# Edge-mask building on the Vector engine in pairs of source groups, with its semaphore counts and the AT refresh ordering

A Trainium2 kernel in raw Bass, reviewed for correctness before it was run.

## The reference

~~~python
import numpy as np
import jax
import jax.numpy as jnp
def _softmax(x, axis=-1):
    return jax.nn.softmax(x, axis=axis)
def _gelu(x):
    return jax.nn.gelu(x, approximate=True)
def _silu(x):
    return jax.nn.silu(x)
def _sigmoid(x):
    return jax.nn.sigmoid(x)
def _layernorm(x, axis=-1, eps=1e-5):
    m = jnp.mean(x, axis=axis, keepdims=True)
    v = jnp.var(x, axis=axis, keepdims=True)
    return (x - m) / jnp.sqrt(v + eps)
def _scatter_add(tgt, idx, src, axis=0):
    return tgt.at[idx].add(src)
def _segment_sum(src, seg, n):
    return jax.ops.segment_sum(src, seg, n)
kernel_name = 'mk_adj_resnorm_d1_adj_256_2992c4'
def setup_inputs(seed: int = 0):
    np.random.seed(seed)
    _w = jnp.asarray
    def _rec_inputs():
        import jax
        import jax.numpy as jnp
        _gk = jax.random.key(seed)
        x = -0.000929 + 1 * jax.random.normal(jax.random.fold_in(_gk, 1), (8192, 256), jnp.float32)
        _a = jax.random.bernoulli(jax.random.fold_in(_gk, 2), 0.000976562, (8192, 8192))
        _a = jnp.logical_or(_a, jnp.swapaxes(_a, -1, -2))
        _a = jnp.logical_or(_a, jnp.eye(8192, dtype=bool))
        adj = _a.astype(jnp.int32)
        return x, adj
    x, adj = _rec_inputs()
    def _L0_gnn_setup():
        import jax, jax.numpy as jnp
        import numpy as np
        N = 4096
        IN_F = 256
        OUT_F = 64
        HEADS = 4
        NEG_SLOPE = 0.2
        key = jax.random.key(seed)
        k1, k2, k3, k4 = jax.random.split(key, 4)
        x = jax.random.normal(k1, (N, IN_F), dtype=jnp.float32)
        W = jax.random.normal(k2, (HEADS, IN_F, OUT_F), dtype=jnp.float32) * (1.0 / np.sqrt(IN_F))
        a = jax.random.normal(k3, (HEADS, 2 * OUT_F), dtype=jnp.float32) * (1.0 / np.sqrt(2 * OUT_F))
        adj_matrix = jax.random.randint(k4, (N, N), 0, 2, dtype=jnp.int32)
        return {'x': x, 'W': W, 'a': a, 'adj_matrix': adj_matrix}
    _L0_gnn_all = _L0_gnn_setup()
    _L0_gnn_in = {k: v for k, v in _L0_gnn_all.items() if k in ('W', 'a', )}
    del _L0_gnn_all
    return {
        "x": x,
        "adj": adj,
        "L0_gnn_W": _L0_gnn_in["W"],
        "L0_gnn_a": _L0_gnn_in["a"],
    }
def reference(x, adj, L0_gnn_W, L0_gnn_a):
    import jax
    import jax.numpy as jnp
    def _L0_gnn_ref(x, W, a, adj_matrix):
        import jax, jax.numpy as jnp
        import numpy as np
        N = 4096
        IN_F = 256
        OUT_F = 64
        HEADS = 4
        NEG_SLOPE = 0.2
        heads, in_f, out_f = W.shape
        n = x.shape[0]
        xt = jnp.einsum('ni,hio->hno', x, W)
        src = jnp.einsum('hnf,hf->hn', xt, a[:, :out_f])
        dst = jnp.einsum('hnf,hf->hn', xt, a[:, out_f:])
        e = jax.nn.leaky_relu(src[:, :, None] + dst[:, None, :], NEG_SLOPE)
        mask = (adj_matrix > 0)[None, :, :]
        e = jnp.where(mask, e, -jnp.inf)
        attention = jax.nn.softmax(e, axis=2)
        h_prime = jnp.einsum('hij,hjf->hif', attention, xt)
        return h_prime.transpose(1, 0, 2).reshape(n, heads * out_f)
    x = _layernorm(x + _L0_gnn_ref(x, L0_gnn_W, L0_gnn_a, adj), axis=-1)
    return x
_drawn_inputs = setup_inputs
def setup_inputs(seed=0):
    import zlib
    import numpy as np
    out = dict(_drawn_inputs(seed))
    spreads = {}
    factors = {}
    for name, (base, spread) in spreads.items():
        noise = np.random.default_rng([zlib.crc32(name.encode()), seed]).standard_normal(out[name].shape)
        drawn = base * np.exp(spread * noise) if base else spread * noise
        out[name] = jnp.asarray(drawn.astype(out[name].dtype))
    for name, factor in factors.items():
        out[name] = (out[name] * factor).astype(out[name].dtype)
    return out
~~~

## The kernel before

This version passed the check below.

Parts that the change does not touch are left out, as marked.

~~~python
import concourse.bass as bass
from concourse import mybir
from contextlib import ExitStack
def gat_residual_norm(nc: bass.Bass, x: bass.AP, adj: bass.AP, W: bass.AP, a: bass.AP, out: bass.AP):
    fp32 = mybir.dt.float32
    fp16 = mybir.dt.float16
    fp8 = mybir.dt.float8e5
    fp8e4 = mybir.dt.float8e4
    u32 = mybir.dt.uint32
    i32 = mybir.dt.int32
    i8 = mybir.dt.int8
    u8 = mybir.dt.uint8
    ALU = mybir.AluOpType
    ACT = mybir.ActivationFunctionType
    AX = mybir.AxisListType
    RMAX = bass.bass_isa.ReduceOp.max
    P = 128
    N, F = x.shape
    H, _, O = W.shape
    B = 4
    T = 8
    CW = B * P
    RW = T * P
    NG = N // CW
    NC = N // RW
    NP = NC * H
    R = N // P
    KF = F // P
    VO = O + 1
    HV = 4 * VO
    SV = B * HV
    WX = F + P // 4
    NQ = NG // 4
    NB = 4
    NX = 8
    NS = 2
    UN = 2 * NG
    HALF = NG // 2
    SLOPE = 0.2
    EPS = 1e-5
    LOW = 2.0 ** 14
    EDGE = (0x40404040, 0x04040404)
    assert N % RW == 0 and F == KF * P and H == 4 and H * O == F and NG % NB == 0
    ctx = ExitStack()
    with ctx:
        def sb(name, shape, dt):
            return ctx.enter_context(nc.sbuf_tensor(name, shape, dt))
        def sem(name):
            return ctx.enter_context(nc.semaphore(name))
        AT = sb("AT", [P, NG, B, 2, P], u32)
# ... lines 51 to 56 left out
        M = sb("M", [P, H], fp32)
# ... lines 58 to 67 left out
        def words(start, n):
            return big[:, start:start + n]
        sgn = words(0, 4096).bitcast(i8).rearrange("p (n b i) -> p n b i", n=NB, b=B)
        srow = words(4096, 2048).rearrange("p (n i) -> p n i", n=2)
        neg = words(6144, 4096).bitcast(fp8).rearrange("p (n b i) -> p n b i", n=NB, b=B)
        VR = 10240
        Vr = words(VR, 8320).bitcast(fp16)
        u = words(18560, 1040).rearrange("p (q v) -> p q v", v=VO)
        y = [words(start, 2048).rearrange("p (t f) -> p t f", t=T) for start in (19600, 21648)]
        XW = B * F
# ... lines 78 to 84 left out
        e1 = dM
        late = AT[:, HALF:NG].rearrange("p g b s i -> p (g b s i)").bitcast(fp32)
        xg = [late[:, n * XW:(n + 1) * XW].rearrange("p (b f) -> p b f", b=B) for n in range(NX)]
        UW = B * H * VO
        U1, U2 = [[late[:, n * UW:(n + 1) * UW].rearrange("p (h b v) -> p h b v", b=B, h=H) for n in ns] for ns in ((0, 1), (2, 3))]
        acc = ctx.enter_context(nc.psum_tensor("acc", [P, 6, 512], fp32))
        tp = ctx.enter_context(nc.psum_tensor("tp", [P, 2, 512], fp32))
        s_dram = nc.dram_tensor("s_rows", [H, N], fp32, kind="Internal").ap()
        v_dram = nc.dram_tensor("v_parts", [H, NG, P, SV], fp16, kind="Internal").ap()
# ... lines 94 to 122 left out
        tp_done = sem("tp_done")
        at_done = sem("at_done")
        row_in = [sem("row_in0"), sem("row_in1")]
        cmp_done = sem("cmp_done")
        sgn_done = sem("sgn_done")
        pos_done = sem("pos_done")
        neg_done = sem("neg_done")
        sums_done = sem("sums_done")
        part_done = sem("part_done")
        low_done = sem("low_done")
        u_done = sem("u_done")
        wden_done = sem("wden_done")
        den_done = sem("den_done")
        rden_done = sem("rden_done")
        share_done = sem("share_done")
        wu_done = sem("wu_done")
        half_added = sem("half_added")
        added = sem("added")
        res_in = [sem("res_in0"), sem("res_in1")]
        stats_done = sem("stats_done")
        mv_done = sem("mv_done")
        pow_done = sem("pow_done")
        shift_done = sem("shift_done")
        norm_done = sem("norm_done")
        out_done = sem("out_done")
        norm_last = sem("norm_last")
        eps_added = sem("eps_added")
        out_last = sem("out_last")
        pe_passed = sem("pe_passed")
        pool_passed = sem("pool_passed")
        dve_passed = sem("dve_passed")
        block = ctx.enter_context(nc.Block())
        adj_v = adj.rearrange("(c p t) (g w) -> c g p t w", p=P, t=B, w=CW)
        x_v = x.rearrange("(g b p) f -> g p b f", p=P, b=B)
        res_v = x.rearrange("(c t p) f -> c p t f", p=P, t=T)
        out_v = out.rearrange("(c t p) f -> c p t f", p=P, t=T)
        s_v = s_dram.rearrange("h (c w) -> h c w", w=RW)
        sgnu = sgn.bitcast(u8)
        pos = sgn.bitcast(fp8)
        natw = [nat[:, n].rearrange("p w t -> p (w t)").bitcast(fp32) for n in range(2)]
        dflat = d_all[:, :, :].rearrange("p r h -> p (r h)")
        pair = tp[:, :, :].rearrange("p n i -> p (n i)")
        def word(t, n):
            return t[:, n].rearrange("p b i -> p (b i)").bitcast(u32)
        def edges(g):
            return AT[:, g].rearrange("p b s i -> p (b s i)")
        def xt_of(n):
            return acc[:, 2 * n:2 * n + 2, :].rearrange("p k n -> p (k n)").rearrange("p (b h o) -> p h b o", b=B, h=H)
        def e_row(e, g):
            return e[:, g * B:(g + 1) * B, :].rearrange("p b h -> p h b")
        def e_of(e, g):
            return e_row(e, g).unsqueeze(3).broadcast_to([P, H, B, O])
        def V_part(n, part):
            return Vst[n].rearrange("p h b v -> p (h b) v")[:, :, part * VO:(part + 1) * VO]
        def rows_of(U):
            return U.rearrange("p h b v -> p (h b) v")
        def slot(t, cd):
            q = t * 2 + cd
            return (q // 3, (q % 3) * 2 * VO) if q < 12 else (q // 2 - 2, (q % 2) * 2 * VO)
        PARTS = ((0, 6), (6, 12), (12, 16))
        PART_OF_ROWS = (0, 0, 0, 1, 1, 1, 2, 2)
        ROWS_OF_PART = (slice(0, 3), slice(3, 6), slice(6, 8))
        def acc_part(part, half):
            q0, q1 = PARTS[part]
            n = (q1 - q0) // 2
            v = acc[:, 2 * part:2 * part + 2, 0:n * 2 * VO].rearrange("p k (s n) -> p k s n", s=n)
            return v[:, :, :, half * VO:(half + 1) * VO]
        def u_part(part):
            q0, q1 = PARTS[part]
            return u[:, q0:q1, :].rearrange("p (k s) v -> p k s v", k=2)
        AHEAD = 2
        def made_at(first, s):
            if not first:
                return [s // 2] if s % 2 == 1 else []
            if s < NG:
                return [k - UN for k in range(NG, UN) if AHEAD + 1 + (k - NG) * 2 // 3 == s]
            return [k for k in range(UN) if k * 3 // 2 == s - NG]
        EARLY = 3
        def made_with(g):
            return [g + EARLY] if g + EARLY < NG else []
        def stage(g):
            return (g + 2) % 3
# ... lines 205 to 208 left out
        SIGNS_WITH = {9: 0, 11: 1, 13: 2, 15: 3}
        def turned_at(first, s):
            if first:
                return [k + i for k in made_at(True, s) for i in (-1, 0) if k % 2 == 1]
            return [s // 2 - 1, s // 2] if s % 4 == 3 else []
        def kept_at(first, after_first, s):
            if first:
                return [(s - NG) // 3 - 1] if s > NG and (s - NG) % 3 == 0 else [HALF * 2 - 1] if s == H * NG - 1 else []
            if s == 2:
                return [] if after_first else [-1]
            return [(s - 6) // 4] if s % 4 == 2 else []
        def scalar_blocks(g, first=False, last=False):
            if first:
                return B - 1 if g % 4 == 3 else B
            return B - g % 2 if not last else B if g == 0 else B - 1
        def compared(g, h, first, last):
            if first:
                return (g + 1) // 2 if h == 0 else HALF + (h - 1) * NQ + (g + 1) // 4
            return h * (NG - 1) + g if last else h * HALF + (g + 1) // 2
        def compared_ahead(c):
            return (c - 1) * H * HALF + HALF + (H - 1) * NQ
        def measured_at(s, last):
            if last:
                return [2 * (s - 12), 2 * (s - 12) + 1] if 12 <= s < NG else []
            steps = (13, 15, NG + 3, NG + 5, NG + 13, NG + 15, 2 * NG + 3, 2 * NG + 5)
            return [steps.index(s)] if s in steps else []
        def normalised_at(s, last):
            if last:
                steps = (NG + 8, NG + 13, 2 * NG + 3, 2 * NG + 8, 2 * NG + 13, 3 * NG + 3, 3 * NG + 8, 3 * NG + 13)
            else:
                steps = (3 * NG + 3, 3 * NG + 7, 3 * NG + 11, 3 * NG + 15, 4 * NG + 3, 4 * NG + 7, 4 * NG + 11, 4 * NG + 15)
            return [steps.index(s)] if s in steps else []
        def sums4():
            return u.rearrange("p (t c) v -> p t c v", c=2)
        @block.sync
        def _(sp):
# ... lines 245 to 264 left out
            for g in range(NG):
# ... lines 266 to 275 left out
                for q in range(NG):
                    if q < 11 and last_x_under(q) == g:
                        sp.wait_ge(proj_done, g + 1)
                        sp.wait_ge(*staged(q))
                        load_V(0, q)
            sp.wait_ge(*staged(NG - 3))
            for q in range(11, NG):
                sp.wait_ge(*staged(NG - 2 if q < NG - 1 else NG - 1))
                load_V(0, q)
            def chunk(c, first=False, more=2):
                for h in range(H):
                    for g in range(NG):
                        s = h * NG + g
                        z = s - 2
                        if not (first and z < 0) and not (more == 0 and h == H - 1 and g >= 2):
                            sp.wait_ge(sums_done, 4 * NG * c + z + 5)
                            load_V((z // NG + 1) % H, z % NG)
                        if g == 3 and h < H - 1:
                            load_rows(c, h + 1)
                        if g == 3 and h == H - 1 and more:
                            load_rows(c + 1, 0)
                        for k in made_at(first, s):
                            ahead = (k + 4) // UN + 1
                            if ahead <= more:
                                load(c + ahead, (k + 4) % UN)
            chunk(0, first=True)
            for c in range(1, NC - 2):
                chunk(c)
            chunk(NC - 2, more=1)
            chunk(NC - 1, more=0)
            for part in range(3):
                if part < 2:
                    sp.wait_ge(norm_done, T * (NC - 1) + ROWS_OF_PART[part].stop)
                else:
                    sp.wait_ge(norm_last, 1)
                sp.dma_start(out_v[NC - 1][:, ROWS_OF_PART[part]], y[(NC - 1) % 2][:, ROWS_OF_PART[part]]).then_inc(out_last, 16)
            sp.wait_ge(out_last, 48)
        @block.gpsimd
        def _(pool):
# ... lines 315 to 345 left out
            pool.wait_ge(ab_done, 1)
            pool.wait_ge(neg_done, 14 + 4)
            load_res(0, 0)
            load_res(1, 1)
# ... lines 350 to 379 left out
        def _(act):
# ... lines 381 to 385 left out
            def keep_first(k):
                act.wait_ge(tp_done, k + 3)
                nc.scalar.activation(AT[:, k // 2, :, k % 2, :].bitcast(fp32), tp[:, k % 2, :].rearrange("p (b i) -> p b i", b=B),
                                     ACT.Copy).then_inc(at_done, 1)
            for g in range(NG):
                act.wait_ge(xTp_done, g + 1)
                nc.scalar.activation(xT[g].rearrange("p k b q -> p (k b q)"),
                                     acc[:, g % 2 * 2:g % 2 * 2 + 2, :].rearrange("p k n -> p (k n)"), ACT.Copy).then_inc(xT_done, 1)
                if g > 3 and g % 4 == 3:
                    store_s(g // 4 - 1)
            store_s(NQ - 1)
# ... lines 397 to 404 left out
            def sign(g, h, b):
                r = (g * B + b) * H + h
                return nc.scalar.activation(sgn[:, g % NB, b, :], srow[:, h % 2, :], ACT.Sign,
                                            bias=dflat[:, r:r + 1], scale=-1.0)
            for g in range(NG):
# ... lines 410 to 424 left out
                if g in SIGNS_WITH:
# ... lines 426 to 429 left out
                    for b in range(scalar_blocks(z)):
                        ins = sign(z, 0, b)
                    ins.then_inc(sgn_done, 1)
            def low(p, part):
                if part < 2:
                    act.wait_ge(part_done, 2 * p + part + 1)
                else:
                    act.wait_ge(sums_done, (p + 1) * NG + 4)
                if p == 0 and part == 0:
                    act.wait_ge(*staged(NG - 2))
                if part == 0:
                    act.wait_ge(added, p + 1)
                nc.scalar.activation(u_part(part), acc_part(part, 1), ACT.Copy, scale=1.0 / LOW).then_inc(low_done, 1)
            def normalise(c, n, ts):
                if ts:
                    act.wait_ge(shift_done, 2 * c + 2)
                for t in ts:
                    nc.scalar.activation(y[n][:, t, :], y[n][:, t, :], ACT.Identity, bias=shift[:, t:t + 1],
                                         scale=rstd[:, t:t + 1]).then_inc(norm_done, 1)
            def chunk(c, n, first=False, second=False, last=False):
                for h in range(H):
                    p = c * H + h
                    act.wait_ge(row_in[h % 2], 32 * c + 16 * (h // 2 + 1))
                    for g in range(len(SIGNS_WITH) if first and h == 0 else 0, NG):
                        if first and h == 0:
                            for k in made_at(True, g - 4):
                                keep_first(UN + k)
                        act.wait_ge(sums_done, p * NG + g + 1)
                        blocks = scalar_blocks(g, first and h > 0, last)
                        for b in range(blocks):
                            ins = sign(g, h, b)
                            if b == blocks - 1:
                                ins.then_inc(sgn_done, 1)
                            if g == 2 and b < 3 and not (first and h == 0):
                                low(p - 1, b)
                        if not first and not second:
                            normalise(c - 2, n, normalised_at(H * NG + h * NG + g, False))
                        if not first:
                            normalise(c - 1, 1 - n, normalised_at(h * NG + g, last))
                    if first and h == 0:
                        for z in range(NG - 4, NG):
                            for k in made_at(True, z):
# ... lines 472 to 474 left out
            for c in range(2, NC - 1):
                chunk(c, c % 2)
            chunk(NC - 1, 1, last=True)
            for part in range(3):
                low(NP - 1, part)
# ... lines 480 to 482 left out
                    nc.scalar.activation(y[(NC - 1) % 2][:, t, :], y[(NC - 1) % 2][:, t, :], ACT.Identity, bias=shift[:, t:t + 1],
                                         scale=rstd[:, t:t + 1]).then_inc(norm_done, 1)
        @block.vector
        def _(dve):
            dve.sem_inc(conv_done, 4)
            dve.sem_inc(sums_done, 4)
            dve.sem_inc(neg_done, 4)
            dve.sem_inc(u_done, 3)
            dve.sem_inc(added, 1)
            dve.sem_inc(at_done, 2)
            dve.sem_inc(tp_done, 2)
            dve.wait_ge(w_in, 16 * KF)
            dve.wait_ge(a_in, 16)
            nc.vector.memset(Wx[:, :, F + 2 * H:WX], 0.0).then_inc(wx_done, 1)
            wv = Wx[:, :, 0:F].rearrange("p k (h o) -> p k h o", h=H)
            for n in range(2):
                for k in range(KF):
                    if n and k == 0:
                        dve.wait_ge(wx_done, 2)
                    nc.vector.tensor_tensor(out=prod[:, k], in0=wv[:, k], in1=aB[:, :, n * O:(n + 1) * O],
                                            op=ALU.mult).then_inc(prod_done, 1)
                dve.wait_ge(prod_done, KF * (n + 1))
                nc.vector.tensor_reduce(Wx[:, :, F + n * H:F + (n + 1) * H], prod, AX.X, ALU.add).then_inc(wx_done, 1)
            def convert(k, u, plane):
                dve.wait_ge(raw_in[u % 4], 16 * (k // 4) + 16)
                dve.wait_ge(tp_done, k + 1)
                dve.sem_inc(dve_passed, 1)
                to = nat[:, u % 2].rearrange("p (z w) t -> p z t w", z=2)
                of = raw[:, u % 4].rearrange("p t (z w) -> p z t w", z=2)
                if plane == 0:
                    nc.vector.tensor_scalar(to.bitcast(fp8e4), of, 0.0, 1.0, ALU.is_gt, ALU.add, saturate=False).then_inc(conv_done, 1)
                else:
                    nc.vector.tensor_scalar(to, of, 0.0, 59.0, ALU.is_gt, ALU.add).then_inc(conv_done, 1)
            def keep_pair(k, j, plane, n, g):
                dve.wait_ge(tp_done, k + 4)
                z = (g - j) % NG
                dve.wait_ge(pos_done if z == 0 else neg_done, n + 1 if z == 0 else n - z + 5)
                nc.vector.scalar_tensor_tensor(out=edges(j), in0=edges(j), scalar=EDGE[plane], in1=pair.bitcast(u32),
                                               op0=ALU.bitwise_and, op1=ALU.bitwise_or).then_inc(at_done, 2)
            def by_nodes(q):
                dve.wait_ge(sdT_done, q + 1)
                of = acc[:, 5, :].rearrange("p (b z n) -> p z b n", b=B, z=4)
                nc.vector.tensor_copy(s_all[:, q * 4 * B:(q + 1) * 4 * B, :].rearrange("p (z b) h -> p z b h", b=B),
                                      of[:, :, :, 0:H]).then_inc(s_kept, 1)
                nc.vector.tensor_copy(d_all[:, q * 4 * B:(q + 1) * 4 * B, :].rearrange("p (z b) h -> p z b h", b=B),
                                      of[:, :, :, H:2 * H]).then_inc(s_kept, 1)
            for q in range(NQ):
                dve.wait_ge(thin_done, 4 * q + 4)
                if q >= NS:
                    dve.wait_ge(s_out[q % NS], 64 * (q // NS))
                    dve.wait_ge(sdT_done, q - NS + 1)
                nc.vector.tensor_copy(sd[q % NS], acc[:, 4, :]).then_inc(sd_done, 1)
                if q:
                    by_nodes(q - 1)
            convert(0, 0, 0)
            by_nodes(NQ - 1)
            dve.wait_ge(s_kept, 2 * NQ)
            nc.vector.tensor_reduce(mx[:, :], d_all[:, :, :].rearrange("p r h -> p h r"), AX.X, ALU.max).then_inc(mx_done, 1)
            convert(1, 1, 0)
            dve.wait_ge(M_done, 1)
            Mb = M[:, :].unsqueeze(1).broadcast_to([P, R, H])
            nc.vector.tensor_tensor(out=dM, in0=d_all[:, :, :], in1=Mb, op=ALU.subtract).then_inc(exp_in, 1)
            nc.vector.tensor_tensor(out=tM, in0=s_all, in1=Mb, op=ALU.add).then_inc(exp_in, 1)
            dve.wait_ge(exp_in, 2)
            nc.vector.tensor_scalar(dflat, dflat, -1.0, None, ALU.mult).then_inc(nd_done, 1)
            nc.vector.tensor_scalar(tN, tM, 1.0 - SLOPE, 0.0, ALU.mult, ALU.min).then_inc(exp_in, 1)
            nc.vector.tensor_scalar(tP, tM, SLOPE - 1.0, 0.0, ALU.mult, ALU.min).then_inc(exp_in, 1)
            convert(2, 2, 0)
            dve.wait_ge(exp_done, 2)
            nc.vector.tensor_scalar(e1, e1, LOW, None, ALU.mult).then_inc(scaled, 1)
            nc.vector.tensor_scalar(e2, e2, LOW, None, ALU.mult).then_inc(scaled, 1)
            dve.wait_ge(scaled, 2)
            def table(g):
                n = g % 2
                dve.wait_ge(proj_done, g + 1)
                if g > 1:
                    dve.wait_ge(lo_done, g - 1)
                nc.vector.tensor_tensor(out=U1[n][:, :, :, 0:O], in0=xt_of(n), in1=e_of(e1, g), op=ALU.mult).then_inc(U_done, 1)
                nc.vector.tensor_tensor(out=U2[n][:, :, :, 0:O], in0=xt_of(n), in1=e_of(e2, g), op=ALU.mult).then_inc(U_done, 1)
            def lows(g):
                n, z = g % 2, stage(g)
                dve.wait_ge(hi_done, 2 * g + 2)
                nc.vector.scalar_tensor_tensor(out=V_part(z, 1), in0=V_part(z, 0), scalar=-LOW, in1=rows_of(U1[n]),
                                               op0=ALU.mult, op1=ALU.add)
                nc.vector.scalar_tensor_tensor(out=V_part(z, 3), in0=V_part(z, 2), scalar=-LOW, in1=rows_of(U2[n]),
                                               op0=ALU.mult, op1=ALU.add).then_inc(lo_done, 1)
            def compares(n, g, h, blocks):
                dve.wait_ge(sums_done, n + 1)
                for b in range(blocks, B):
                    r = (g * B + b) * H + h
                    ins = nc.vector.tensor_scalar(sgnu[:, g % NB, b, :], srow[:, h % 2, :], dflat[:, r:r + 1], 255.0,
                                                  ALU.is_gt, ALU.mult)
                ins.then_inc(cmp_done, 1)
            def masks_of(n, g, plane, cmps, kept):
                dve.wait_ge(at_done, kept)
                dve.wait_ge(cmp_done, cmps)
                dve.wait_ge(sgn_done, n + 1)
                nc.vector.scalar_tensor_tensor(out=word(sgn, g % NB), in0=word(sgn, g % NB), scalar=EDGE[plane], in1=edges(g),
                                               op0=ALU.bitwise_and, op1=ALU.bitwise_and).then_inc(pos_done, 1)
            def rest_of(n, g, plane, kept):
                dve.wait_ge(at_done, kept)
                dve.wait_ge(sums_done, n + 1)
                dve.wait_ge(pos_done, n + 1)
                nc.vector.scalar_tensor_tensor(out=word(neg, g % NB), in0=edges(g), scalar=EDGE[plane], in1=word(sgn, g % NB),
                                               op0=ALU.bitwise_and, op1=ALU.bitwise_xor).then_inc(neg_done, 1)
            def compares_ahead(z):
                if scalar_blocks(z + 1) < B:
                    compares(z + 1, z + 1, 0, scalar_blocks(z + 1))
            for g in range(NG):
                table(g)
                if g == NG - 1:
                    dve.wait_ge(row_in[0], 16)
                    for z in range(AHEAD):
                        masks_of(z, z, 0, compared(z, 0, True, False), 2 * z + 4)
                        compares_ahead(z)
                        rest_of(z, z, 0, 2 * z + 4)
                if g:
                    lows(g - 1)
                for k in made_with(g):
                    convert(k, k, 0)
            lows(NG - 1)
            dve.wait_ge(at_done, NG + 2)
            def high(p, part):
                dve.wait_ge(low_done, 3 * p + part + 1)
                nc.vector.tensor_tensor(out=u_part(part), in0=u_part(part), in1=acc_part(part, 0), op=ALU.add).then_inc(u_done, 1)
            def inverse(p):
                dve.wait_ge(den_done, p + 1)
                nc.vector.reciprocal(rden[:, :], den[:, :]).then_inc(rden_done, 1)
            def weigh(p):
                dve.wait_ge(share_done, p + 1)
                u4 = sums4()[:, :, :, 0:O]
                nc.vector.tensor_tensor(out=u4, in0=u4, in1=share[:, :, :].unsqueeze(3).broadcast_to([P, T, 2, O]),
                                        op=ALU.mult).then_inc(wu_done, 1)
            def add_pos(p, ec, eh, n):
                dve.wait_ge(res_in[n], 8 * (ec - n) + 16)
                dve.wait_ge(wu_done, p + 1)
                yh = y[n][:, :, eh * O:(eh + 1) * O]
                nc.vector.tensor_tensor(out=yh, in0=yh, in1=sums4()[:, :, 0, 0:O], op=ALU.add).then_inc(half_added, 1)
            def add_neg(p, eh, n):
                dve.wait_ge(half_added, p + 1)
                yh = y[n][:, :, eh * O:(eh + 1) * O]
                nc.vector.tensor_tensor(out=yh, in0=yh, in1=sums4()[:, :, 1, 0:O], op=ALU.add).then_inc(added, 1)
            def moments(c, n, ts):
                if ts:
                    dve.wait_ge(added, 4 * c + 5)
                for t in ts:
                    nc.vector.bn_stats(stats[:, t, 0:6], y[n][:, t, :]).then_inc(stats_done, 1)
            def moments_half(t):
                dve.wait_ge(added, NP - 1)
                dve.wait_ge(mv_done, NC - 1)
                nc.vector.bn_stats(stats[:, t, 0:6], y[(NC - 1) % 2][:, t, 0:F // 2]).then_inc(stats_done, 1)
            def spread(c):
                dve.wait_ge(stats_done, T * c + T)
                dve.sem_inc(dve_passed, 1)
                for t in range(T):
                    ins = nc.vector.bn_aggr(mv[:, t, :], stats[:, t, 0:6])
                ins.then_inc(mv_done, 1)
            def chunk(c, plane, first=False, after_first=False, more=True):
                last = [UN * c + 2 * g + 4 for g in range(NG)]
                for h in range(H):
                    dve.wait_ge(row_in[h % 2], 32 * c + 16 * (h // 2 + 1))
                    for g in range(NG):
                        s = h * NG + g
                        n = c * H * NG + s
                        p = c * H + h - 1
                        def units():
                            for k in made_at(first, s):
                                if k < 0:
                                    convert(UN * (c + 1) + k, k + UN, plane)
                                elif more:
                                    convert(UN * (c + 1) + k, k, 1 - plane)
                        ec, eh = (c - 1, H - 1) if h == 0 else (c, h - 1)
                        ended = not (first and h == 0)
                        made = first and n < AHEAD
                        if not made:
                            masks_of(n, g, plane, (0 if first else compared_ahead(c)) + compared(g, h, first, not more), last[g])
                        if ended and g == 1:
                            high(p, 0)
                        by_scalar = scalar_blocks((g + 1) % NG, first and h > 0, not more)
                        if by_scalar < B and not made:
                            compares(n + 1, g + 1, h, by_scalar)
                        for j in kept_at(first, after_first, s):
                            if j < 0:
                                keep_pair(UN * (c + 1) + 2 * j, j + NG, 1 - plane, n, g)
                            elif more:
                                keep_pair(UN * (c + 1) + 2 * j, j, plane, n, g)
                                last[j] = UN * (c + 1) + 2 * j + 4
                        busy = g == 1 if ended else True
                        if not busy:
                            units()
                        if ended and g == 12:
                            add_pos(p, ec, eh, 1 - plane if h == 0 else plane)
                        if not made:
                            rest_of(n, g, plane, last[g])
                        if ended:
                            if g == 1:
                                high(p, 1)
                                high(p, 2)
                            if g == 5:
                                inverse(p)
                            if g == 8:
                                weigh(p)
                            if g == 12:
                                add_neg(p, eh, 1 - plane if h == 0 else plane)
                        if busy:
                            units()
                        if not first:
                            moments(c - 1, 1 - plane, measured_at(s, not more))
                            if not more and 4 <= s - 3 * NG < 4 + T:
                                moments_half(s - 3 * NG - 4)
                            if s == (NG + 2 if not more else 2 * NG + 13):
                                spread(c - 1)
            chunk(0, 0, first=True)
            chunk(1, 1, after_first=True)
            for c in range(2, NC - 1):
                chunk(c, c % 2)
            chunk(NC - 1, 1, more=False)
            def finish(part):
                c, p, n, r = NC - 1, NP - 1, (NC - 1) % 2, ROWS_OF_PART[part]
                u4 = sums4()[:, r]
                w = ab[:, R - T:R, H - 1, :][:, r]
                high(p, part)
                dve.wait_ge(u_done, 3 * p + part + 4)
                nc.vector.tensor_tensor(out=wden[:, r, :], in0=u4[:, :, :, O], in1=w, op=ALU.mult).then_inc(wden_done, 1)
                dve.wait_ge(wden_done, p + part + 1)
                nc.vector.tensor_tensor(out=den[:, r], in0=wden[:, r, 0], in1=wden[:, r, 1], op=ALU.add).then_inc(den_done, 1)
                dve.wait_ge(den_done, p + part + 1)
                nc.vector.reciprocal(rden[:, r], den[:, r]).then_inc(rden_done, 1)
                dve.wait_ge(rden_done, p + part + 1)
                nc.vector.tensor_tensor(out=share[:, r, :], in0=w, in1=rden[:, r].unsqueeze(2).broadcast_to([P, r.stop - r.start, 2]),
# ... lines 713 to 752 left out
        def _(pe):
# ... lines 754 to 788 left out
            def turn_alone(k):
                pe.wait_ge(conv_done, k + 5)
                pe.wait_ge(at_done, k + 1)
                for b in range(B):
                    ins = nc.tensor.transpose(tp[:, k % 2, b * P:(b + 1) * P], natw[k % 2][:, b * P:(b + 1) * P], ident[:, :])
                ins.then_inc(tp_done, 1)
            def turn_masks(k, u):
                pe.wait_ge(conv_done, k + 5)
                pe.wait_ge(at_done, k + 2 - u % 2)
                for b in range(B):
                    o = (2 * b + u % 2) * P
                    ins = nc.tensor.transpose(pair[:, o:o + P], natw[u % 2][:, b * P:(b + 1) * P], ident[:, :])
                ins.then_inc(tp_done, 1)
            for g in range(NG):
                turn_x(g)
                if g == 4:
                    pe.wait_ge(wx_done, 3)
                if g > 4 and g % 4 == 1:
                    thin(g // 4 - 1)
                if g > 4 and g % 4 == 3:
                    turn_sd(g // 4 - 1)
            thin(NQ - 1)
# ... lines 811 to 821 left out
            def sums(p, g):
                pe.wait_ge(pos_done, p * NG + g + 1)
                pe.wait_ge(v_in[g], 16 * p + 16)
                pe.sem_inc(pe_passed, 1)
                opened = set()
                def add(b, cd, t):
                    m = (pos, neg)[cd]
                    k, o = slot(t, cd)
                    opens = g == 0 and k not in opened
                    opened.add(k)
                    v = g * SV + b * HV + cd * 2 * VO
                    return nc.tensor.matmul(acc[:, k, o:o + 2 * VO], m[:, g % NB, b, t * P:(t + 1) * P], Vr[:, v:v + 2 * VO],
                                            start=opens, stop=False, skip_group_check=True)
                if g in (0, NG - 1):
                    pe.wait_ge(neg_done, p * NG + g + 5)
                    pe.sem_inc(pe_passed, 1)
                    for t in range(T):
                        if g == 0 and t in (0, 3, 6):
                            pe.wait_ge(u_done, 3 * p + PART_OF_ROWS[t] + 1)
                            pe.sem_inc(pe_passed, 1)
                        for b in range(B):
                            for cd in range(2):
                                ins = add(b, cd, t)
                        if g == NG - 1 and t in (2, 5):
                            ins.then_inc(part_done, 1)
                else:
                    for cd in range(2):
                        if cd:
                            pe.wait_ge(neg_done, p * NG + g + 5)
                            pe.sem_inc(pe_passed, 1)
                        for b in range(B):
                            for t in range(T):
                                ins = add(b, cd, t)
                ins.then_inc(sums_done, 1)
            def one_pass(p, units):
                for g in range(NG):
# ... lines 858 to 870 left out
_INS = ['x', 'adj', 'L0_gnn_W', 'L0_gnn_a']
_OUTS = [((8192, 256), 'float32')]
def kernel(**inputs):
# ... lines 874 to 879 left out
    for name in _INS:
        a = _np.ascontiguousarray(inputs[name])
        arrays[f"in_{name}_dram"] = a
        args.append(nc.dram_tensor(f"in_{name}_dram", a.shape, _mybir.dt.from_np(a.dtype), kind="ExternalInput").ap())
    for i, (shape, dtype) in enumerate(_OUTS):
        dt = _mybir.dt.from_np(_np.dtype(dtype))
        args.append(nc.dram_tensor(f"out_{i}_dram", shape, dt, kind="ExternalOutput").ap())
# ... lines 887 to 890 left out
~~~

## The change

After the first pass, the Vector engine builds the positive and negative edge masks for two neighbouring source groups with one instruction each, instead of one instruction per group. This halves the number of mask instructions and their fixed cost. Even steps do the compares, `masks_of_two` and `rest_of_two` for groups g and g+1, raising `pos_done` and `neg_done` by 2. The first pass keeps the single-group path, and `keep_pair` waits on both mask semaphores so that it never rewrites edges that are still being read.

~~~diff
--- before.py
+++ after.py
@@ -163,8 +163,12 @@
         dflat = d_all[:, :, :].rearrange("p r h -> p (r h)")
         pair = tp[:, :, :].rearrange("p n i -> p (n i)")
         def word(t, n):
             return t[:, n].rearrange("p b i -> p (b i)").bitcast(u32)
+        def words_of(t, n):
+            return t[:, n:n + 2].rearrange("p n b i -> p (n b i)").bitcast(u32)
+        def edges_of(g):
+            return AT[:, g:g + 2].rearrange("p g b s i -> p (g b s i)")
         def edges(g):
             return AT[:, g].rearrange("p b s i -> p (b s i)")
         def xt_of(n):
             return acc[:, 2 * n:2 * n + 2, :].rearrange("p k n -> p (k n)").rearrange("p (b h o) -> p h b o", b=B, h=H)
@@ -514,10 +518,10 @@
                 else:
                     nc.vector.tensor_scalar(to, of, 0.0, 59.0, ALU.is_gt, ALU.add).then_inc(conv_done, 1)
             def keep_pair(k, j, plane, n, g):
                 dve.wait_ge(tp_done, k + 4)
-                z = (g - j) % NG
-                dve.wait_ge(pos_done if z == 0 else neg_done, n + 1 if z == 0 else n - z + 5)
+                dve.wait_ge(pos_done, n - n % 2 + 2)
+                dve.wait_ge(neg_done, n + 4 + n % 2)
                 nc.vector.scalar_tensor_tensor(out=edges(j), in0=edges(j), scalar=EDGE[plane], in1=pair.bitcast(u32),
                                                op0=ALU.bitwise_and, op1=ALU.bitwise_or).then_inc(at_done, 2)
             def by_nodes(q):
                 dve.wait_ge(sdT_done, q + 1)
@@ -584,8 +588,23 @@
                 dve.wait_ge(sums_done, n + 1)
                 dve.wait_ge(pos_done, n + 1)
                 nc.vector.scalar_tensor_tensor(out=word(neg, g % NB), in0=edges(g), scalar=EDGE[plane], in1=word(sgn, g % NB),
                                                op0=ALU.bitwise_and, op1=ALU.bitwise_xor).then_inc(neg_done, 1)
+            def masks_of_two(n, g, plane, cmps, kept):
+                for k in kept:
+                    dve.wait_ge(at_done, k)
+                dve.wait_ge(cmp_done, cmps)
+                dve.wait_ge(sgn_done, n + 2)
+                of = words_of(sgn, g % NB)
+                nc.vector.scalar_tensor_tensor(out=of, in0=of, scalar=EDGE[plane], in1=edges_of(g),
+                                               op0=ALU.bitwise_and, op1=ALU.bitwise_and).then_inc(pos_done, 2)
+            def rest_of_two(n, g, plane, kept):
+                for k in kept:
+                    dve.wait_ge(at_done, k)
+                dve.wait_ge(sums_done, n + 2)
+                dve.wait_ge(pos_done, n + 2)
+                nc.vector.scalar_tensor_tensor(out=words_of(neg, g % NB), in0=edges_of(g), scalar=EDGE[plane], in1=words_of(sgn, g % NB),
+                                               op0=ALU.bitwise_and, op1=ALU.bitwise_xor).then_inc(neg_done, 2)
             def compares_ahead(z):
                 if scalar_blocks(z + 1) < B:
                     compares(z + 1, z + 1, 0, scalar_blocks(z + 1))
             for g in range(NG):
@@ -653,14 +672,22 @@
                                     convert(UN * (c + 1) + k, k, 1 - plane)
                         ec, eh = (c - 1, H - 1) if h == 0 else (c, h - 1)
                         ended = not (first and h == 0)
                         made = first and n < AHEAD
-                        if not made:
-                            masks_of(n, g, plane, (0 if first else compared_ahead(c)) + compared(g, h, first, not more), last[g])
+                        single = first and h == 0
+                        ahead = 0 if first else compared_ahead(c)
+                        if single and not made:
+                            masks_of(n, g, plane, ahead + compared(g, h, first, not more), last[g])
+                        if not single and g % 2 == 0:
+                            if scalar_blocks(g, first, not more) < B:
+                                compares(n, g, h, scalar_blocks(g, first, not more))
+                            if scalar_blocks(g + 1, first, not more) < B:
+                                compares(n + 1, g + 1, h, scalar_blocks(g + 1, first, not more))
+                            masks_of_two(n, g, plane, ahead + compared(g + 1, h, first, not more), (last[g], last[g + 1]))
                         if ended and g == 1:
                             high(p, 0)
-                        by_scalar = scalar_blocks((g + 1) % NG, first and h > 0, not more)
-                        if by_scalar < B and not made:
+                        by_scalar = scalar_blocks((g + 1) % NG)
+                        if single and by_scalar < B and not made:
                             compares(n + 1, g + 1, h, by_scalar)
                         for j in kept_at(first, after_first, s):
                             if j < 0:
                                 keep_pair(UN * (c + 1) + 2 * j, j + NG, 1 - plane, n, g)
@@ -671,10 +698,12 @@
                         if not busy:
                             units()
                         if ended and g == 12:
                             add_pos(p, ec, eh, 1 - plane if h == 0 else plane)
-                        if not made:
+                        if single and not made:
                             rest_of(n, g, plane, last[g])
+                        if not single and g % 2 == 0:
+                            rest_of_two(n, g, plane, (last[g], last[g + 1]))
                         if ended:
                             if g == 1:
                                 high(p, 1)
                                 high(p, 2)
~~~

## The check

The check is the build for the chip, then a run in the instruction-level simulator with its race detector on. The run must end, and the outputs must be finite and agree with the reference within bounds. The ways it can end:

A. it passes
B. a data race: two accesses to the same memory (SBUF, PSUM or DRAM) that nothing orders, a PSUM bank conflict among them
C. a semaphore race: a wait that different increments can meet, or an increment or clear that is not ordered with a wait and can change what the wait sees
D. deadlock or hang: instructions wait on each other for ever, whether the build finds the cycle, the simulator stops, or the run times out
E. NaN or inf turns up in an output or on the way
F. wrong values: finite, but they differ from the reference by more than the check allows
G. a read of memory that was never written or still holds another tile's data, or an access out of bounds
H. the build refuses the kernel: no space, an operand or instruction that the hardware rules do not allow, or a check of the builder such as low-precision accumulation
I. the chip stops the program with an error

## The review, before the run

The change touches `sgn`, `neg`, `AT`, `pos_done`, `neg_done` and `cmp_done`. Here n is the global step, and `sums_done` and `neg_done` start at 4.

**Deadlock between DVE, ACT and PE.**
- At even n, `masks_of_two` waits `sgn_done >= n + 2`. ACT's sign for n+1 waits `sums_done >= n + 2`, so PE must have finished step n-3. That step belongs to pair (n-4, n-3), already delivered.
- `rest_of_two` needs the same PE step.
- At every program point DVE has delivered at least what it delivered before.
- The pass boundary holds. The pair at g=0 needs only signs 0 and 1, which precede ACT's `low` at g=2. The three `high` calls at g=1 follow both masks, and PE's `u_done` waits are met from there.
- DVE at even s now needs sign s+1, so a `normalise` at even s comes first. That happens only in the last chunk (NG+8 is the first). `spread` ran at NG+2 and `inverse` at NG+5. The Pool code that raises `shift_done` is hidden, so this is not fully closed.

**Refresh of AT (least trusted).** `keep_pair` can run between the two halves of a pair and rewrite a group of that pair: s=18 with j=3, and s=62 with j=14.
- For even n it waits `pos_done >= n + 2` (this pair's masks) and `neg_done >= n + 4` (every earlier rest).
- For odd n it waits `pos_done >= n + 1` and `neg_done >= n + 5`, which `rest_of_two(n-1)` has reached. For s=63 that is 68 = 4+64.
- The rewrite keeps `EDGE[plane]`, so `rest_of_two` sees the same current bits. It reads `last` after the update and waits on both entries.
- The Trainium skill's VectorE page says that same-engine order does not make a read-after-write safe. These semaphore waits supply the order.

**Transposes.** Normal chunks turn at s-3 before the keep at s. The first chunk turns at 17+3j and keeps at 19+3j, except j=15, which it keeps at s=63. The converts and `at_done` values those turns need are issued earlier. For j=-1 at s=2, `at_done` reaches UN·c+34, which is `last[15]`, before pair (14, 15).

**Compare counts.**
- A normal chunk compares odd g only, and `compared(g+1)` = h·8+(g+2)//2 matches.
- The first chunk with h>0 compares g%4==3, giving 8+(h-1)·4+(g+2)//4.
- The last chunk compares every g except 0, giving h·15+g+1, with both groups of a pair issued at the even step.
- ACT uses the same `scalar_blocks` arguments, so no block is missed or written twice.
- The first pass still issues its 8 compares through the single path.

**Slot reuse.** Even g gives slots 0–1 or 2–3, so `t[:, n:n + 2]` never wraps.
- Compare n+1 waits for PE step n-3. ACT overwrites slot n+4 only after PE step n.
- PE step n has waited `neg_done >= n + 5`, so the DVE read of `sgn` is finished as well.
- `neg` for n+1 replaces n-3 after `sums_done >= n + 2`.

**Semaphores.** Only DVE raises `pos_done` and `neg_done`. Steps of 2 meet every `>=` wait, and the totals are unchanged. On `at_done`, PE waits for `k + 2 - u % 2` before the first `turn_masks`, which orders ACT's increments before DVE's.

**Shapes and dtypes.** Two slots are 8192 bytes, or 2048 u32 words. `edges_of` gives 2·4·2·128 = 2048 words. The merged dimensions are contiguous, as in the existing `late` view. The in-place operands coincide exactly.

**PSUM, uninitialised reads, numerics.** `tp` and `acc` keep their order. Signs and compares fill all four blocks before the masks. The bitwise operations are unchanged.

**Boundary.** Step 15 issues no compare because `scalar_blocks(0)` is 4. Pairing starts at n=16 with `sgn_done` and `pos_done` both counting from 16.

Chances: A 0.88, B 0.03, C 0.02, D 0.04, E 0.005, F 0.015, G 0.003, H 0.005, I 0.002.

Forecast: A.

## The result

The version passed the check. It also gave the right result on a Trainium2 chip.

## An earlier try

An earlier version of this change failed with a data race:

~~~text
RaceCondition: Single-core race (core 0)
WRITE(AT) without proper synchronization with prior op READ(AT) which is DVE instruction #291, but this WRITE is only synchronized with DVE instructions through #290.
Prior Instruction I-5852 : DVE TensorScalarPtr out=[dt.uint32@big_set+8192:[[26224, 128], [1, 2048]]] in=[dt.uint32@AT_set+14336:[[16384, 128], [1, 2048]], 1077952576, dt.uint32@big_set+2048:[[26224, 128], [1, 2048]]] op0=AluOpType.bitwise_and reverse0=False op1=AluOpType.bitwise_xor reverse1=False apply_transpose=False is_tensor_scalar_addr=False is_scalar_tensor_tensor=True is_tensor_tensor_scan=False negate_second_output=False  update:S[neg_done]+=2
Current Instruction I-5855 : DVE TensorScalarPtr out=[dt.uint32@AT_set+15360:[[16384, 128], [1, 1024]]] in=[dt.uint32@AT_set+15360:[[16384, 128], [1, 1024]], 1077952576, dt.uint32@tp_set:[[1024, 128], [1, 1024]]] op0=AluOpType.bitwise_and reverse0=False op1=AluOpType.bitwise_or reverse1=False apply_transpose=False is_tensor_scalar_addr=False is_scalar_tensor_tensor=True is_tensor_tensor_scan=False negate_second_output=False  update:S[at_done]+=2
~~~

From that version to this one:

~~~diff
--- before.py
+++ after.py
@@ -513,20 +513,20 @@
                 dve.sem_inc(dve_passed, 1)
                 to = nat[:, u % 2].rearrange("p (z w) t -> p z t w", z=2)
                 of = raw[:, u % 4].rearrange("p t (z w) -> p z t w", z=2)
                 if plane == 0:
                     nc.vector.tensor_scalar(to.bitcast(fp8e4), of, 0.0, 1.0, ALU.is_gt, ALU.add, saturate=False).then_inc(conv_done, 1)
                 else:
                     nc.vector.tensor_scalar(to, of, 0.0, 59.0, ALU.is_gt, ALU.add).then_inc(conv_done, 1)
             def keep_pair(k, j, plane, n, g):
                 dve.wait_ge(tp_done, k + 4)
-                z = (g - j) % NG
-                dve.wait_ge(pos_done if z == 0 else neg_done, n + 1 if z == 0 else n - z + 5)
+                dve.wait_ge(pos_done, n - n % 2 + 2)
+                dve.wait_ge(neg_done, n + 4 + n % 2)
                 nc.vector.scalar_tensor_tensor(out=edges(j), in0=edges(j), scalar=EDGE[plane], in1=pair.bitcast(u32),
                                                op0=ALU.bitwise_and, op1=ALU.bitwise_or).then_inc(at_done, 2)
             def by_nodes(q):
                 dve.wait_ge(sdT_done, q + 1)
                 of = acc[:, 5, :].rearrange("p (b z n) -> p z b n", b=B, z=4)
                 nc.vector.tensor_copy(s_all[:, q * 4 * B:(q + 1) * 4 * B, :].rearrange("p (z b) h -> p z b h", b=B),
                                       of[:, :, :, 0:H]).then_inc(s_kept, 1)
                 nc.vector.tensor_copy(d_all[:, q * 4 * B:(q + 1) * 4 * B, :].rearrange("p (z b) h -> p z b h", b=B),
                                       of[:, :, :, H:2 * H]).then_inc(s_kept, 1)
~~~

## Which parts matter

Each of these was run through the same check:

- the change without its part at lines 518 to 519 (from `z = (g - j) % NG`) of the kernel before: failed with a data race ("RaceCondition: Single-core race (core 0) / WRITE(AT) without proper synchronization with prior op READ(AT) which is DVE instruction #291, but this WRITE is only synchronized with DVE instructions through #290. / Prior Instruction I-5852 : DVE TensorScalarPtr out=[dt.uint32@big_set+8192:[[26224, 128], [1, 2048]]] in=[dt.uint32@AT_set+14336:[[16384, 128], [1, 2048]], 1077952576, dt.uint32@big_set+2048:[[26224, 128], [1, 2048]]] op0=AluOpType.bitwise_and reverse0=False op1=AluOpType.bitwise_xor reverse1=False apply_transpose=False is_tensor_scalar_addr=Fals")

## Why

**Layout.** `AT` is `[P, NG, B, 2, P]` words with NG = 16, so one group is 1024 words and a pair is 2048. `edges_of(g)` and `words_of(t, n)` each cover 2048 words. The race report shows the same size, `[1, 2048]`.

**What decides: the waits in `keep_pair`.** The earlier try kept the old formula and failed. The run with that part of the change left out failed with the same report. The report can be placed by counting.
- The write at `AT_set+15360` is 15·1024, which is group 15.
- The earlier read at `AT_set+14336` covers groups 14 and 15. It updates `neg_done` by 2, so it is `rest_of_two` for the pair (14, 15).
- Both scalars are 1077952576 = 0x40404040, which is `EDGE[0]`.
- Group 15 is kept at s = 63 of chunk 0, from `if s == H * NG - 1`, with plane 0. Chunks 2 to 7 keep it as j = -1 at s = 2. There even the old formula waits for `neg_done >= n + 2`, which the last pair's rest reaches.

So the failing trip is n = 63, g = 15, j = 15. The old code has z = 0 and, of the two mask semaphores, waits on `pos_done >= 64` alone. `masks_of_two(62)` already satisfies that.

In the single-group kernel this was enough. At step 63 `rest_of` came after the keep and waited for the new `at_done`. With pairs, `rest_of_two(62)` has already been issued at s = 62 and may still be reading group 15. The new `dve.wait_ge(neg_done, n + 4 + n % 2)` asks for 68. The start value 4 plus 64 steps gives 68 only when that instruction has finished.

**The other half of the same edit.** In chunks 1 to 6, s = 18 keeps j = 3 while the pair is (2, 3). The old formula gives z = 15 and waits on `neg_done` for step n - 15 only. Nothing in it would order the write after `masks_of_two`, which has just been issued and reads group 3. `dve.wait_ge(pos_done, n - n % 2 + 2)` supplies that order. This case was not run by itself; the failing runs report the chunk 0 race.

**Rewriting inside a pair.** At s = 18 and s = 62 the keep falls between the pair's two mask instructions.
- The value survives, because the keep retains `EDGE[plane]` and ORs in the other plane. `rest_of_two` uses only those bits.
- The order comes from `for k in kept: dve.wait_ge(at_done, k)`, with both `last` entries read after the update.
- Passing only `last[g]` would leave the read of group 3 at s = 18 without a wait on its rewrite (not run).

**Counts.** The pairs raise `pos_done` and `neg_done` by 2, so each total is still one per step. An increment of 1 on `pos_done` would leave `rest_of_two` itself waiting for ever for `pos_done >= n + 2` (not run). `compared(g + 1, ...)` covers both groups: h·8 + (g+2)//2 in a middle chunk and h·15 + g + 1 in the last.

**Slots and progress.** Pairs start at even g, so slots are 0–1 or 2–3 of four. `dve.wait_ge(sums_done, n + 2)`, with a start value of 4, means PE has finished through n - 3, the last user of slot n + 1. `sgn_done >= n + 2` needs the same PE step, whose masks were issued earlier, in an earlier pair or in the single path.

**Not settled.** The left-out run restores the old formula as a whole, so it does not show each new wait to be needed. The tuple of `at_done` waits, the moved compares and the counts were not tested by removal. The Pool code and much of the PE schedule are left out above. For those parts the absence of deadlock rests on the passing run.

## On a chip

The simulator checks order by semaphores and does not show how long a real Vector pipeline leaves two instructions overlapping. The skill's VectorE page reports stale same-engine reads on trn2 where no semaphore stands between consecutive instructions; the `at_done` waits in `rest_of_two` put such a read after a write, though here the bits that `rest_of_two` uses are the same before and after the rewrite. The new waits in `keep_pair` put a write after a read, which those measurements do not cover. The version gave the right result on a Trainium2 chip; nothing shown measures whether pairing made it faster.

## The review in hindsight

The forecast was right, and the review put its least trust in the place that the failing runs point to. The deciding step was working out the odd case with numbers: "which `rest_of_two(n-1)` has reached. For s=63 that is 68 = 4+64." That is the trip and the count that separate this version from the earlier try. It also found the keeps that fall inside a pair, s=18 and s=62, and closed them by the wait values and the preserved bits.

One sentence is too broad: "At every program point DVE has delivered at least what it delivered before." In the last chunk the compares for an even g used to be issued at step g - 1 and now come at step g, so `cmp_done` rises later. In the code shown only the Vector engine's own mask instructions wait on `cmp_done`, and `masks_of_two` still follows both compares within step g, so the conclusion stands.

The open point about `shift_done` was marked as such, since the Pool code is left out; the passing run closes it.

## What to carry to other kernels

When two steps' instructions are merged into one, the later step's reads move to an earlier place in program order. Recheck every in-place writer that relied on coming before such a read. Rewrite its wait from the position of the merged instruction within the pair, for even and odd steps separately, and test the trips where the writer touches a member of the current pair. Being on the same engine does not order such a write after the read: the race detector refused exactly that here.
